# A change to a kernel

A Trainium2 kernel in raw Bass. Each change is traced through the code before it is run; then its result is given, and at the end why.

## The inputs

From the reference program:

~~~python
kernel_name = 'mk_early_fusion_embed_d1_tok_img768_r4_3b362c'
~~~

The reference program's inputs, by name, type and shape:

~~~text
x: float32 [8, 3, 128, 128]
x_txt: int32 [8, 128]
itok_BS_0_4999: int32 [8, 128]
mask_BS_i0_1: int32 [8, 128]
pos_BS: int32 [8, 128]
L0_tok_patch_w: float32 [192, 3, 16, 16]
L0_tok_patch_b: float32 [192]
L0_tok_ln_g: float32 [192]
L0_tok_ln_b: float32 [192]
L0_tok_qkv_w: float32 [192, 576]
L0_tok_qkv_b: float32 [576]
L0_tok_proj_w: float32 [192, 192]
L0_tok_proj_b: float32 [192]
L0_tok_ff1_w: float32 [192, 768]
L0_tok_ff1_b: float32 [768]
L0_tok_ff2_w: float32 [768, 192]
L0_tok_ff2_b: float32 [192]
L0_txt_word_table: float32 [30522, 192]
L0_txt_domain_table: float32 [1250, 128]
L0_txt_pos_table: float32 [128, 192]
L0_txt_type_table: float32 [2, 192]
L0_txt_proj_w: float32 [192, 128]
L0_txt_proj_b: float32 [192]
L0_txt_ln_gamma: float32 [192]
L0_txt_ln_beta: float32 [192]
L0_attn_ln1_g: float32 [192]
L0_attn_ln1_b: float32 [192]
L0_attn_attn_qkv_w: float32 [192, 576]
L0_attn_attn_qkv_b: float32 [576]
L0_attn_attn_proj_w: float32 [192, 192]
L0_attn_attn_proj_b: float32 [192]
L0_attn_ssm_qkv_w: float32 [192, 576]
L0_attn_ssm_qkv_b: float32 [576]
L0_attn_ssm_out_w: float32 [192, 192]
L0_attn_ssm_out_b: float32 [192]
L0_attn_ssm_ln_g: float32 [192]
L0_attn_ssm_ln_b: float32 [192]
L0_attn_out_w: float32 [192, 192]
L0_attn_out_b: float32 [192]
L0_attn_mlp_w1: float32 [192, 768]
L0_attn_mlp_b1: float32 [768]
L0_attn_mlp_w2: float32 [768, 192]
L0_attn_mlp_b2: float32 [192]
L0_attn_lnm_g: float32 [192]
L0_attn_lnm_b: float32 [192]
L0_ffn_gate_w: float32 [16, 192]
L0_ffn_shared_wg: float32 [2, 192, 768]
L0_ffn_shared_wu: float32 [2, 192, 768]
L0_ffn_shared_wd: float32 [2, 768, 192]
L0_ffn_wg: float32 [16, 192, 768]
L0_ffn_wu: float32 [16, 192, 768]
L0_ffn_wd: float32 [16, 768, 192]
~~~

## The kernel

This version passes the check below. Parts that the changes do not touch are left out, as marked.

~~~python
import numpy as np
import concourse.bass as bass
from concourse import mybir
from contextlib import ExitStack
F32 = mybir.dt.float32
I32 = mybir.dt.int32
U32 = mybir.dt.uint32
ALU = mybir.AluOpType
ACT = mybir.ActivationFunctionType
AX = mybir.AxisListType
B = 8
IMG = 64
TXT = 128
L = IMG + TXT
D = 192
DM = 128
DR = D - DM
REST = (slice(DR, DM), slice(0, DR))
FF = 768
FM = FF // 128
NH, DH = 12, 16
HG = NH // 4
NI = B * IMG
IT = NI // 128
PAIRS = B // 2
PT = 2 * L
TP = PT // 128
NT = PAIRS * TP
NTOK = B * L
# ... lines 30 to 32 left out
RF = TOPK * NTOK // 128
# ... lines 34 to 36 left out
FR = RF // RR
# ... lines 38 to 46 left out
GROUPS = PAIRS * HG
HP = NH // 2
TURNED_HEADS = [4 * (k % HG) + k // HG for k in list(range(0, NH, 2)) + list(range(1, NH, 2))]
WARM = 18
VB0 = 4 * HP * DH
VA, V2A, VT, V2T, VI = range(5)
VB = 5
UP_BANKS = (5, 6, 7, 5, 6, 7)
DOWN_BANKS = (7, 5, 6)
CHUNKS = ((0, 0), (1, 0), (0, 1), (1, 1), (0, 2), (1, 2))
EARLY = 4
COLS = {}
_c = 0
for _name, _n in [("tok_ln_g", 2), ("tok_ln_b", 2), ("tok_ff1_b", FM), ("tok_ff2_b", 2), ("tok_q_b", HG),
                  ("tok_k_b", HG), ("tok_v_b", 2), ("tok_proj_b", 2), ("ln1_g", 2), ("ln1_b", 2), ("q_b", 3), ("k_b", 3),
                  ("attn_proj_b", 2), ("ssm_ln_g", 2), ("ssm_ln_b", 2),
                  ("lnm_g", 2), ("lnm_b", 2), ("mlp_b1", FM), ("iota", 1), ("kind", 1)]:
    COLS[_name] = _c
    _c += _n
NCOL = _c
ROWS = {}
_c = 0
# ... lines 69 to 72 left out
def build(nc, a, out):
    ctx = ExitStack()
    with ctx:
# ... lines 76 to 79 left out
        ident = sb("ident", [128, 128])
        ones = sb("ones", [1, 512])
        cols = sb("cols", [128, NCOL])
# ... lines 83 to 109 left out
        minus_half = sb("minus_half", [128, 4])
# ... lines 111 to 114 left out
        h_sb = sb("h_sb", [128, IT + B, D])
# ... lines 116 to 119 left out
        earlier = sb("earlier", [128, 128])
# ... lines 121 to 124 left out
        st_in = sb("st_in", [128, IT + B, 6])
        mv_in = sb("mv_in", [128, IT + B, 2])
        ve_in = sb("ve_in", [128, IT + B])
        rs_in = sb("rs_in", [128, IT + B])
# ... lines 129 to 131 left out
        PS = ctx.enter_context(nc.psum_tensor("PS", [128, 8, 512], F32))
# ... lines 133 to 143 left out
        names = """patch_mm a_ve a_rs a_z a_zT a_x a_ff1 a_h a_ff2 a_y a_mm a_q a_k a_vmm a_v a_pb a_s a_sub a_exp
            a_pT a_ptc a_o a_on a_oT a_at a_pj a_x1 a_hmm h_img
            t_hot t_dT t_dc t_pm t_rd t_ve t_rs t_z t_g h_txt
            p_ve1 p_rs1 p_x p_ve2 p_rs2 p_z p_zT p_xn
# ... lines 148 to 155 left out
        S = {n: sem(n) for n in names}
        scr = ExitStack()
        def tb(name, shape, dt=F32):
            return scr.enter_context(nc.sbuf_tensor(name, shape, dt))
# ... lines 160 to 165 left out
        y1T = tb("y1T", [128, 2, NI])
        words = tb("words", [128, B, D])
        aTA = tb("aTA", [128, 2, NI])
        ptA = tb("ptA", [128, HP, 128])
        w_patch = tb("w_patch", [128, FM, D])
        patches = tb("patches", [128, FM, NI])
        place = tb("place", [128, B * TXT], I32)
        place_hot = tb("place_hot", [128, B, TXT])
        kind = tb("kind", [2, B * TXT], I32)
        kind_hot = tb("kind_hot", [2, B, TXT])
        dom = tb("dom", [128, B, 128])
        w_txt = tb("w_txt", [128, D])
        w_pos = tb("w_pos", [128, D])
        w_kind = tb("w_kind", [2, D])
        b_kind = tb("b_kind", [2, D])
        domT = tb("domT", [128, B, 128])
        w_tqk = tb("w_tqk", [128, HG, 3, 128])
        w_tv = tb("w_tv", [128, 2, D])
        pe_tab = tb("pe_tab", [128, 2, IMG])
        gam_txt = tb("gam_txt", [128, D])
        bet_txt = tb("bet_txt", [128, D])
        tq = tb("tq", [128, HG, NI])
        tk = tb("tk", [128, HG, NI])
        pA = tb("pA", [128, 2, NH, IMG])
        zA = tb("zA", [128, IT, D])
        oA = tb("oA", [128, IT, D])
        tv = tb("tv", [128, B, HP, DH + 1])
        mxA = tb("mxA", [128, NH])
        rcA = tb("rcA", [128, NH])
        pb2 = tb("pb2", [128, 2])
        ids = tb("ids", [128, 2, B], I32)
        mvT = tb("mvT", [128, B, 2])
        veT = tb("veT", [128, B])
        rsT = tb("rsT", [128, B])
        stT = tb("stT", [128, 6])
# ... lines 201 to 210 left out
        va = tb2("va", [128, 2 * 2 * VB * NH, HS])
# ... lines 212 to 233 left out
        before = tb3("before", [128, NT, E_R])
# ... lines 235 to 268 left out
        def col(name, i=0, n=128):
            return cols[0:n, COLS[name] + i:COLS[name] + i + 1]
        def row(name, n=D):
            return rows[0:1, ROWS[name]:ROWS[name] + n]
        def values_at(p, s, kind, lo=0, hi=128, n=DH, count=1):
            at = (((p % 2) * 2 + s) * VB + kind) * NH
            return va[lo:hi, at:at + count * NH, 0:n]
        def first_rows(p, kind, at):
            o = (p % 2) * 2 * VB * NH
            v = va[at:at + 1, o:o + 2 * VB * NH, 0:DH].rearrange("p (s k) e -> p s k e", s=2)
            return v[:, :, kind * NH:kind * NH + NH, :]
        def project_place(p, k):
            return k if p == 0 or k == 2 else 1 - k
        def normal_at(t):
            p, k = divmod(t, TP)
            return p if k == 0 else IT + 2 * p + k - 1
        def head_rows(g, r, linear):
            first = (32 * (r // 2) if not linear else 64 + 32 * (r // 2)) if g == 2 else 64 * g + 32 * (r // 2)
            return slice(first, first + 32), 2 if g == 2 else (1 if linear else 0)
# ... lines 288 to 307 left out
        def slots_of(r, k):
            first = [r * FR + k] if k < FR else [r * 2 + RF, r * 2 + (RF + 1)]
            return [slice(i, i + 1) if isinstance(i, int) else bass.ds(i, 1) for i in first]
# ... lines 311 to 321 left out
        def _(sp):
            for dst, name in ((w_patch, "w_patch"), (patches, "patches")):
                sp.dma_start(dst[:, :, :], a[name]).then_inc(ld_patch, 16)
            for dst, name in ((ident, "ident"), (cols, "cols"), (rows, "rows")):
                sp.dma_start(dst[:, :], a[name]).then_inc(ld_const, 16)
            sp.dma_start(place[:, :], a["place"].broadcast_to([128, B * TXT])).then_inc(ld_txt, 16)
            sp.dma_start(kind[:, :], a["kind"].broadcast_to([2, B * TXT])).then_inc(ld_txt, 16)
# ... lines 329 to 332 left out
            for dst, name in ((pe_tab, "pe_tab"), (w_tff2, "w_tff2"), (w_tv, "w_tv"), (w_tproj, "w_tproj")):
# ... lines 334 to 349 left out
            sp.dma_start(x_slots.rearrange("(i p) d -> p i d", p=128),
                         zeros[:, :].rearrange("p (o d) -> p o d", o=1).broadcast_to([128, RT, D])).then_inc(S["zeroed"], 16)
# ... lines 352 to 371 left out
            for i in range(NT):
                sp.wait_ge(S["o_done"], i + 1)
                p, t = divmod(i, TP)
                if t == 0:
                    for k in range(2):
                        sp.dma_start(out[2 * p + k, 0:IMG, :], acc[IMG * k:IMG * k + IMG, i, :]).then_inc(stored, 16)
                else:
                    sp.dma_start(out[2 * p + t - 1, IMG:L, :], acc[:, i, :]).then_inc(stored, 16)
            sp.wait_ge(stored, 16 * 2 * B)
        @block.gpsimd
        def _(pool):
            pool.dma_start(ids[:, :, :], a["ids"]).then_inc(ld_idx, 16)
            pool.memset(ones[:, :], 1.0).then_inc(set_up, 1)
            pool.memset(minus_half[:, :], -0.5).then_inc(set_up, 1)
# ... lines 386 to 388 left out
            pool.memset(tv[:, :, :, DH:DH + 1], 1.0).then_inc(set_up, 1)
            def fetch(dst, table, j):
                for b in range(B):
# ... lines 392 to 395 left out
            fetch(dom, "domain_table", 0)
            for i in range(IT):
                pool.wait_ge(S["a_ve"], i + 1)
                pool.tensor_tensor(rs[:, i:i + 1], ve[:, i:i + 1], minus_half[:, 0:1], ALU.pow).then_inc(S["a_rs"], 1)
            fetch(words, "word_table", 1)
            def text_gain(b):
                pool.wait_ge(S["t_z"], b + 1)
                pool.tensor_tensor(words[:, b, :], words[:, b, :], gam_txt[:, :], ALU.mult).then_inc(S["t_g"], 1)
# ... lines 404 to 415 stand in the diff
            pool.memset(sm[:, :, :], NEG).then_inc(set_up, 1)
            pool.memset(pb[:, :, :, SQ:PT], 0.0)
# ... lines 418 to 434 stand in the diff
                pool.tensor_tensor(rs[:, 0:TP], ve[:, 0:TP], minus_half[:, 0:TP], ALU.pow).then_inc(S[r], 1)
            def phi(p, k):
                at = 4 * p + k + 1
                chunk = 1 + k // 2
                half = slice(0, 128) if k < 2 else slice(DR, 128)
                n = half.stop - half.start
                e = ee[half, k % 2, :]
# ... lines 442 to 445 left out
                pool.tensor_tensor(carrier_p[half, :], minus_half[half, 0:1], minus_half[half, 1:2], ALU.add)
# ... lines 447 to 449 left out
                if k % 2:
                    pool.tensor_tensor(km[half, chunk, :], km[half, chunk, :], e, ALU.add).then_inc(S["phi"], 1)
                else:
                    pool.tensor_tensor(rt[half, :], rt[half, :], e, ALU.add).then_inc(S["phi_s"], 1)
                    pool.wait_ge(S["phi_s"], 2 * p + k // 2 + 1)
                    for odd in range(2):
                        ins = pool.tensor_tensor(qm[half, odd, chunk, :], rt[half, :],
                                                 parity[half, 2 + odd:3 + odd].broadcast_to([n, PT]), ALU.mult)
# ... lines 458 to 465 left out
            for q in range(PAIRS + 1):
# ... lines 467 to 479 left out
                if q == 0:
                    pool.wait_ge(S["p_z"], B + IT)
                    pool.tensor_tensor(h_sb[:, :, :], h_sb[:, :, :],
                                       b_m2[:, :].rearrange("p (o d) -> p o d", o=1).broadcast_to([128, NT, D]), ALU.add
                                       ).then_inc(S["pool_step"], 1)
                    pool.wait_ge(S["fold_v"], 1)
                    pool.tensor_tensor(acc[:, :, :], acc[:, :, :],
                                       const[:, :].rearrange("p (o d) -> p o d", o=1).broadcast_to([128, NT, D]), ALU.add
                                       ).then_inc(S["pool_step"], 1)
                    pool.wait_ge(S["pool_step"], 1)
                else:
# ... lines 491 to 493 left out
                    pool.tensor_tensor(hx[:, 1:TP, :], h_sb[:, IT + 2 * p:IT + 2 * p + 2, :], res[:, 1:TP, :], ALU.add
# ... lines 495 to 525 left out
        def _(act):
            act.wait_ge(ld_const, 48)
            act.wait_ge(set_up, 2)
            act.activation(carrier_a[:, 13:14], minus_half[:, 0:1], ACT.Gelu_apprx_tanh)
            for k in range(2):
                act.wait_ge(S["t_dT"], k + 1)
                act.activation(domT[:, 4 * k:4 * k + 4, :], PS[:, 6 + k, :].rearrange("p (b t) -> p b t", b=4), ACT.Copy).then_inc(S["t_dc"], 1)
            def gelu_tanh(base):
                for m in range(FM):
                    bank = m % 4 if base == 0 else 2 + m % 4
                    act.wait_ge(S["a_ff1"], base + m + 1)
                    act.activation(h1T[:, m, :], PS[:, bank, :], ACT.Gelu_apprx_tanh, bias=col("tok_ff1_b", m)
                                   ).then_inc(S["a_h"], 1)
            gelu_tanh(0)
            act.wait_ge(S["a_ff2"], 2)
            act.activation(y1T[:, 1, :], PS[:, 5, :], ACT.Identity, bias=col("tok_ff2_b", 1)).then_inc(S["a_y"], 1)
            for g in range(HG):
# ... lines 543 to 567 stand in the diff
                for c in range(2):
                    seqs = X[:, c, :].rearrange("p (b s) -> p b s", s=L)
                    ins = act.activation(seqs[:, 4 * n:4 * n + 4, IMG:L], PS[:, c, :].rearrange("p (b s) -> p b s", b=4),
                                         ACT.Identity, bias=col("ln1_b", c), scale=col("ln1_g", c))
                ins.then_inc(S["p_xn"], 1)
            def images_out(i, n, banks):
                act.wait_ge(S["p_zT"], 2 + min(i, 1) + 1)
                for c in range(2):
                    seqs = X[:, c, :].rearrange("p (b s) -> p b s", s=L)
                    ins = act.activation(seqs[:, 2 * i:2 * i + 2 * n, 0:IMG], PS[:, banks[c], 0:128 * n].rearrange("p (b s) -> p b s", s=IMG),
# ... lines 578 to 587 left out
            def keys_out(chunk, bank, rows):
                act.activation(km[rows, chunk, :], PS[rows, bank, 0:PT], ACT.Identity, bias=cols[rows, COLS["k_b"] + chunk:COLS["k_b"] + chunk + 1]
                               ).then_inc(S["k_out"], 1)
            def exponents(p, k, bank, rows):
                c = COLS["q_b" if k % 2 == 0 else "k_b"] + 1 + k // 2
# ... lines 593 to 596 left out
                act.activation(ee[rows, k % 2, :], PS[rows, bank, 0:PT], ACT.Exp, bias=cols[rows, c:c + 1]).then_inc(S["phi_e"], 1)
            def project_out(p, k, banks):
# ... lines 599 to 603 left out
                elif k == 1:
                    exponents(p, 0, a, slice(0, 128))
                    exponents(p, 1, b, slice(0, 128))
                else:
                    keys_out(2, b, slice(0, DR))
                    even_queries(p, 2, a, slice(0, DR))
                    exponents(p, 2, a, slice(DR, 128))
                    exponents(p, 3, b, slice(DR, 128))
            def weights_out(u, hh):
# ... lines 613 to 615 left out
                act.activation(pts[:, hh, :], PS[:, 2, 0:PT], ACT.Copy).then_inc(S["pT_out"], 1)
            def weights(u, hh):
# ... lines 618 to 620 left out
                for t, at in enumerate((slice(0, 128), slice(128, 256), slice(256, SQ + 1))):
                    e = act.activation(pb[:, u % 2, hh, at], sm[:, hh, at], ACT.Exp, bias=nm[:, hh, t:t + 1])
                e.then_inc(S["exp_out"], 1)
            def group_out(G, y):
# ... lines 625 to 627 left out
                act.activation(o_raw[:, y, :], PS[:, 3 + y, 0:PT], ACT.Copy).then_inc(S[("o_soft", "o_lin")[y]], 1)
            def attention_out(p):
# ... lines 630 to 633 left out
                act.activation(aoX[:, 1, :], flat[:, 0:2 * PT], ACT.Copy).then_inc(S["aT_out"], 1)
                act.activation(aoX[:, 0, 0:PT], flat[:, 2 * PT:3 * PT], ACT.Copy).then_inc(S["aT_out"], 1)
                act.activation(mix[DR:128, :], flat[DR:128, 3 * PT:4 * PT], ACT.Copy).then_inc(S["aT_out"], 1)
            def linear_turned(p):
                act.wait_ge(S["z1_mm"], p + 1)
                act.activation(zX[:, 1, :], PS[:, 7, 0:PT], ACT.Copy).then_inc(S["z1_out"], 1)
                act.activation(mix[0:DR, :], PS[0:DR, 6, 0:PT], ACT.Copy).then_inc(S["z1_out"], 1)
# ... lines 641 to 651 left out
            def inputs_turned(p):
                act.wait_ge(S["c_x3T"], p + 1)
                act.activation(X[:, :, PT * p:PT * p + PT], PS[:, 6:8, 0:PT], ACT.Copy).then_inc(S["c_x3s"], 1)
            def step(q, j):
# ... lines 656 to 659 left out
                if j == 4 and q >= 1:
                    act.activation(carrier_a[:, 2 * p + 1:2 * p + 2], minus_half[:, 0:1], ACT.Exp)
                if j == 1 and q == 0:
                    act.wait_ge(S["fold_mm"], 2)
                    act.activation(w_po[:, 0, :], PS[:, 5, 0:D], ACT.Copy).then_inc(S["fold_a"], 1)
                    act.activation(w_po[DR:128, 2, :], PS[DR:128, 6, 0:D], ACT.Copy).then_inc(S["fold_a"], 1)
                elif j == 1:
                    attention_out(p)
                elif j == 2 and q >= 1:
# ... lines 669 to 672 left out
                if j == 0 and q < PAIRS:
                    act.wait_ge(S["su_mm"], q + 1)
                    act.activation(first_rows(q, VI, CH), PS[CH:CH + 1, 7, 0:2 * D].rearrange("p (s h e) -> p s h e", s=2, e=DH), ACT.Copy
                                   ).then_inc(S["vi_row"], 1)
                elif j == 4 and q + 1 < PAIRS:
                    project_out(q + 1, 1, (5, 6))
                elif j == 5 and q + 1 < PAIRS:
# ... lines 680 to 702 left out
            def silu(first, last):
                for n in range(first, last + 1):
# ... lines 705 to 708 left out
            def silu_loop(first, rounds):
                with act.Fori(0, rounds) as r:
                    for k in range(2):
                        act.wait_ge(S["e_up"], r * 2 + (first + k + 1))
                        act.wait_ge(S["e_gu"], r * 2 + (first + k - 1))
                        act.activation(sg[:, (first + k) % 2, :], PS[:, (first + k) % 2, :], ACT.Silu).then_inc(S["e_sg"], 1)
            def table_of(function, place):
                act.activation(carrier_a[:, place:place + 1], minus_half[:, 0:1], function)
# ... lines 717 to 734 left out
            table_of(ACT.Exp, 11)
            act.wait_ge(S["c_ls"], 1)
            act.activation(lg[:, :, :], lg[:, :, :], ACT.Exp).then_inc(S["c_ex"], 1)
# ... lines 738 to 741 left out
            def tokens_out(i, j):
                act.wait_ge(S["r_xT"], i + 1)
                act.activation(xt[:, j, :, :], PS[:, 6 + j, 0:2 * 128].rearrange("p (c t) -> p c t", c=2), ACT.Copy
                               ).then_inc(S["r_xe"], 1)
            def results_out(i, n, j):
# ... lines 747 to 749 left out
                act.activation(ys[:, j, :], PS[:, 4 + j, 0:D], ACT.Copy).then_inc(S["r_ye"], 1)
# ... lines 751 to 772 left out
        def _(dve):
# ... lines 774 to 787 left out
            dve.tensor_scalar(phi_b[:, :], cols[:, COLS["q_b"]:COLS["q_b"] + 6], 1e-4, None, ALU.add)
            for i in range(IT):
                dve.wait_ge(S["patch_mm"], i + 1)
                statistics(PS[:, i, 0:D], i, 1e-5, st[:, 0, :], mv, ve).then_inc(S["a_ve"], 1)
            for i in range(IT):
# ... lines 793 to 803 left out
            dve.wait_ge(S["a_zT"], IT)
            for c in range(2):
                dve.scalar_tensor_tensor(xT[:, c, :].rearrange("p (b s) -> p b s", s=IMG),
                                         PS[:, 4 + c, :].rearrange("p (b s) -> p b s", s=IMG), col("tok_ln_g", c),
                                         pe_tab[:, c:c + 1, :].broadcast_to([128, B, IMG]), ALU.mult, ALU.add).then_inc(S["a_x"], 1)
            def text_sum(b):
# ... lines 810 to 812 left out
                dve.tensor_tensor(words[:, b, :], PS[:, 6 + b // 2 % 2, D * (b % 2):D * (b % 2) + D], words[:, b, :], ALU.add
                                  ).then_inc(S["t_rd"], 1)
                dve.wait_ge(S["t_rd"], b + 1)
# ... lines 816 to 818 left out
                dve.tensor_scalar(words[:, b, :], words[:, b, :], mvT[:, b, 0:1], rsT[:, b:b + 1], ALU.subtract, ALU.mult
                                  ).then_inc(S["t_z"], 1)
            def text_sums(*seqs):
                for b in seqs:
                    text_sum(b)
            def text_norms(*seqs):
                for b in seqs:
                    text_norm(b)
# ... lines 827 to 843 stand in the diff
                dve.tensor_tensor(pA[:, i % 2, :, :].rearrange("p (r g) k -> p r g k", r=4), sc,
                                  mxA[:, :].rearrange("p (r g o) -> p r g o", r=4, o=1).broadcast_to([128, 4, HG, IMG]),
                                  ALU.subtract).then_inc(S["a_sub"], 1)
            def tile_of(t):
                return TP * t if t < IT else TP * ((t - IT) // 2) + 1 + (t - IT) % 2
            def z_in(t):
                return zA[:, t, :] if t < IT else words[:, t - IT, :]
            def norm_statistics(src, tiles, done):
                for t in tiles:
                    ins = dve.bn_stats(st_in[:, t, :], src(t))
                link(ins, True)
                for t in tiles:
                    ins = dve.bn_aggr(mv_in[:, t, :], st_in[:, t, :])
                link(ins)
                at = slice(tiles[0], tiles[-1] + 1)
                dve.tensor_scalar(ve_in[:, at], mv_in[:, at, 1], 1e-5, None, ALU.add).then_inc(S[done], 1)
            def norm_apply(src, dst, tiles, n, ready, done):
                dve.wait_ge(S[ready], n + 1)
                for t in tiles:
                    dve.tensor_scalar(dst(t), src(t), mv_in[:, t, 0:1], rs_in[:, t:t + 1], ALU.subtract, ALU.mult
                                      ).then_inc(S[done], 1)
            def in_h(t):
# ... lines 866 to 905 stand in the diff
                    k = (i * VB + kind_of) * NH
                    dve.memset(va[at:at + 1, k:k + NH, DH:DH + 1], n)
                k = (i * VB + V2T) * NH
                dve.memset(va[0:CH, k:k + NH, 0:DH + 1], 0.0)
            dve.wait_ge(ld_attn, 15 * 16)
            link(dve.tensor_scalar(q_be[:, :], cols[:, COLS["q_b"]:COLS["q_b"] + 3], parity[:, 0:1], None, ALU.mult))
            dve.tensor_tensor(const_b[:, :], cols[:, COLS["attn_proj_b"]:COLS["attn_proj_b"] + 2],
                              cols[:, COLS["ssm_ln_b"]:COLS["ssm_ln_b"] + 2], ALU.add).then_inc(S["set_b"], 1)
            dve.wait_ge(S["set_b"], 1)
# ... lines 915 to 931 stand in the diff
                if 1 <= i <= IT:
                    image_norm(i - 1)
                if i >= 2:
                    image_last_norm(i - 2)
            def odd_queries(chunk, bank, rows):
                c = COLS["q_b"] + chunk
                dve.tensor_scalar(qm[rows, 1, chunk, :], PS[rows, bank, 0:PT], cols[rows, c:c + 1], parity[rows, 1:2],
# ... lines 939 to 945 left out
            def project_out(p, k, banks):
# ... lines 947 to 951 left out
                elif k == 1:
# ... lines 953 to 955 left out
                else:
                    odd_queries(2, a, slice(0, DR))
                    phi_linear(p, 2, a, slice(DR, 128))
                    dve.wait_ge(S["pj_mm"], at + 2)
                    phi_linear(p, 3, b, slice(DR, 128))
            def values_out(p, s, banks):
                bias = b_v[:, :].rearrange("p (k e) -> p k e", e=DH)
                head, tail = banks
                dve.wait_ge(S["v_mm"], 4 * p + 2 * s + 1)
                dve.tensor_tensor(values_at(p, s, VA, count=2), PS[:, head, 0:2 * D].rearrange("p (k e) -> p k e", e=DH), bias, ALU.add
                                  ).then_inc(S["v_out"], 1)
                dve.wait_ge(S["v_mm"], 4 * p + 2 * s + 2)
                dve.tensor_tensor(values_at(p, s, VT), PS[:, tail, 0:D].rearrange("p (k e) -> p k e", e=DH), bias[:, 0:NH, :], ALU.add)
                dve.tensor_tensor(values_at(p, s, V2T, CH), PS[CH:128, tail, D:2 * D].rearrange("p (k e) -> p k e", e=DH),
                                  bias[CH:128, NH:2 * NH, :], ALU.add).then_inc(S["v_out"], 1)
# ... lines 971 to 986 left out
            def in_acc(p):
                return lambda t: acc[:, TP * p + t, :]
            def heads_out(G):
                dve.wait_ge(S["oT_mm"], G + 1)
                o = PS[:, 0:2, :].rearrange("p a b -> p (a b)")[:, 0:6 * 128].rearrange("p (k e) -> p k e", e=HS)
                link(dve.tensor_tensor(rd[:, :], o[:, :, DH], eps_sum[:, :], ALU.add))
# ... lines 993 to 996 left out
                dve.tensor_tensor(oN[:, :, 64 * g:64 * g + 64].rearrange("p k (r e) -> p k r e", e=DH),
                                  o[:, :, 0:DH].rearrange("p (k r) e -> p k r e", r=4),
                                  rd[:, :].rearrange("p (k r o) -> p k r o", r=4, o=1).broadcast_to([128, 6, 4, DH]), ALU.mult
# ... lines 1000 to 1002 left out
            def state_read(p):
# ... lines 1004 to 1006 left out
                dve.tensor_tensor(res[:, :, :], PS[:, 5:8, 0:D],
                                  b_so[:, :].rearrange("p (o d) -> p o d", o=1).broadcast_to([128, TP, D]), ALU.add
# ... lines 1009 to 1022 left out
            def step(q, j):
                u, p = UNITS * q + j, q - 1
                if q < PAIRS:
# ... lines 1026 to 1029 left out
                    dve.copy_predicated(sm[:, :, 0:SQ], keep[:, :].rearrange("p (o k) -> p o k", o=1).broadcast_to([128, 2, SQ]),
# ... lines 1031 to 1035 left out
                if j == 0 and q < PAIRS:
                    dve.wait_ge(S["su_mm"], q + 1)
                    for kind, bank in ((VA, 7), (VT, 6)):
                        v = first_rows(q, kind, 0)
                        dve.tensor_tensor(v, PS[0:1, bank, 0:2 * D].rearrange("p (s h e) -> p s h e", s=2, e=DH), v, ALU.add
                                          ).then_inc(S["v_row"], 1)
                elif j == 1 and q == 0:
                    dve.wait_ge(S["fold_mm"], 3)
                    dve.tensor_copy(const[:, :], PS[:, 7, 0:D]).then_inc(S["fold_v"], 1)
                elif j == 3:
# ... lines 1046 to 1049 left out
                elif j == 4 and q + 1 < PAIRS:
                    project_out(q + 1, 1, (5, 6))
                elif j == 5:
                    if q >= 1:
                        normalised(in_acc(p), in_h_of(p), p, "c_rs3", "c_x3")
# ... lines 1055 to 1138 left out
            for k in range(TOPK):
                top, first, hot = r1[:, 2 + k, :], r1[:, 0, :], chosen[:, k, :, :]
# ... lines 1141 to 1191 left out
            link(dve.tensor_tensor(passed[:, :, :], to_all(ends_row[0:1, :], SLOTS),
                                   slot_no[:, :].rearrange("p (i o) -> p i o", o=1).broadcast_to([1, SLOTS, 2 * E_R]), ALU.is_le))
# ... lines 1194 to 1234 left out
        def _(pe):
# ... lines 1236 to 1239 left out
            def turn_split(low, high, src):
                pe.transpose(low, src[:, 0:DM], ident[:, :])
                return pe.transpose(high, src[:, DR:D], ident[:, :])
# ... lines 1243 to 1247 left out
            for i in range(IT):
                accumulate(PS[:, i, 0:D], [(patches[:, j, 128 * i:128 * i + 128], w_patch[:, j, :]) for j in range(FM)]
                           + [(ones[:, 0:128], row("patch_b"))]).then_inc(S["patch_mm"], 1)
            for k in range(2):
                pe.wait_ge(gathered[k], 64)
                for b in range(4):
                    mm = pe.transpose(PS[:, 6 + k, 128 * b:128 * b + 128], dom[:, 4 * k + b, :], ident[:, :])
                mm.then_inc(S["t_dT"], 1)
            for i in range(IT):
                pe.wait_ge(S["a_z"], i + 1)
                at = slice(128 * i, 128 * i + 128)
                turn_split(PS[:, 4, at], PS[:, 5, at], zA[:, i, :]).then_inc(S["a_zT"], 1)
            def text_terms(k):
                if k < 2:
                    pe.wait_ge(S["t_dc"], k + 1)
                    pe.wait_ge(S["t_hot"], 1)
                    pe.wait_ge(ld_txt, 8 * 16)
                else:
                    pe.wait_ge(S["t_rd"], 2 * k - 2)
                for b in (2 * k, 2 * k + 1):
                    mm = accumulate(PS[:, 6 + k % 2, D * (b % 2):D * (b % 2) + D],
                                    [(domT[:, b, :], w_txt[:, :]), (place_hot[:, b, :], w_pos[:, :]), (kind_hot[:, b, :], w_kind[:, :])])
                mm.then_inc(S["t_pm"], 1)
            def in_pairs(w, k, x, a, b, done):
                pe.matmul(PS[:, a, :], w[:, k, 0, :], x[:, 0, :], start=True, stop=False, skip_group_check=True)
                pe.matmul(PS[:, b, :], w[:, k, 1, :], x[:, 1, :], start=True, stop=False, skip_group_check=True)
                pe.matmul(PS[:, a, :], w[DR:128, k, 2, :], x[DR:128, 1, :], start=False, stop=True, skip_group_check=True
                          ).then_inc(S[done], 1)
                pe.matmul(PS[:, b, :], w[0:DR, k, 2, :], x[0:DR, 0, :], start=False, stop=True, skip_group_check=True
# ... lines 1277 to 1282 left out
            text_terms(0)
            pe.wait_ge(ld_tok, 7 * 16)
            pe.wait_ge(S["a_x"], 2)
            tok_up(xT, 0, 0)
            for m in range(FM):
                pe.wait_ge(S["a_h"], m + 1)
                for c in range(2):
                    mm = pe.matmul(PS[:, 4 + c, :], w_tff2[:, m, DR * c:DR * c + 128], h1T[:, m, :], start=(m == 0), stop=(m == FM - 1),
                                   skip_group_check=True)
# ... lines 1292 to 1300 stand in the diff
            for c in range(2):
                pe.matmul(PS[:, 4 + c, VB0:VB0 + 1], w_tproj[:, c, :], col("tok_v_b", c), start=True, stop=False,
                          skip_group_check=True)
            for c, rows_c in enumerate(REST):
# ... lines 1305 to 1367 stand in the diff
            for c, rows_c in enumerate(REST):
                pe.matmul(PS[:, 2 + c, :], w_tproj[rows_c, 2, :], aTA[rows_c, 1 - c, :], start=False, stop=True, skip_group_check=True
                          ).then_inc(S["a_pj"], 1)
            def turn_text(n):
                pe.wait_ge(S["p_z"], 4 * n + 4)
                if n >= 1:
                    pe.wait_ge(S["p_xn"], n)
                for b in range(4 * n, 4 * n + 4):
                    at = slice(128 * (b % 4), 128 * (b % 4) + 128)
                    mm = turn_split(PS[:, 0, at], PS[:, 1, at], words[:, b, :])
                mm.then_inc(S["p_zT"], 1)
            pe.wait_ge(S["a_x1"], 2)
            tok_up(y1T, FM, 2)
            turn_text(0)
            for i in range(IT):
# ... lines 1383 to 1389 left out
                pe.matmul(PS[:, 6 + i % 2, 0:128], y1T[:, 0, at], ident[:, :], start=False, stop=False, skip_group_check=True)
                pe.matmul(PS[:, 6 + i % 2, 128:D], y1T[DR:128, 1, at], ident[DR:128, DR:128], start=False, stop=True, skip_group_check=True
# ... lines 1392 to 1394 left out
            def turn_images(first, last, banks):
                for i in range(first, last + 1):
                    pe.wait_ge(S["p_z"], B + i + 1)
                    at = slice(128 * (i - first), 128 * (i - first) + 128)
                    mm = turn_split(PS[:, banks[0], at], PS[:, banks[1], at], zA[:, i, :])
# ... lines 1400 to 1402 left out
            def project(p, k, banks, between=None):
# ... lines 1404 to 1409 left out
                pe.matmul(PS[:, a, 0:PT], w_qk[DR:128, k, 2, :], X[DR:128, 1, at], start=False, stop=True, skip_group_check=True
                          ).then_inc(S["pj_mm"], 1)
                pe.matmul(PS[:, b, 0:PT], w_qk[0:DR, k, 2, :], X[0:DR, 0, at], start=False, stop=True, skip_group_check=True
                          ).then_inc(S["pj_mm"], 1)
            def project_values(p, s, banks):
                a, b = banks
                first = PT * p + L * s
                head, tail = slice(first, first + 128), slice(first + CH, first + L)
                pe.matmul(PS[:, a, 0:2 * D], X[:, 0, head], w_v[:, 0, :], start=True, stop=False, skip_group_check=True)
                pe.matmul(PS[:, b, 0:2 * D], X[:, 1, tail], w_v[:, 1, :], start=True, stop=False, skip_group_check=True)
                pe.matmul(PS[:, a, 0:2 * D], X[DR:128, 1, head], w_v[DR:128, 2, :], start=False, stop=True, skip_group_check=True
                          ).then_inc(S["v_mm"], 1)
                pe.matmul(PS[:, b, 0:2 * D], X[0:DR, 0, tail], w_v[0:DR, 2, :], start=False, stop=True, skip_group_check=True
# ... lines 1423 to 1433 left out
            def scores(q, j):
                g, odd = divmod(j, 2)
                first = PT * q
# ... lines 1437 to 1450 left out
            def linear_scores(q, j):
                g, s = divmod(j, 2)
                first = L * s
                for r in (0, 2, 1, 3):
                    rows, chunk = head_rows(g, r, True)
                    pe.matmul(PS[:, r // 2, L * (r % 2):L * (r % 2) + 128], km[rows, chunk, first:first + 128],
                              qm[rows, r % 2, chunk, first + CH:first + L], start=True, stop=True)
                for c in (0, 2):
                    for r in (0, 2, 1, 3):
                        rows, chunk = head_rows(g, r, True)
                        at = slice(first + CH * c, first + CH * c + CH)
# ... lines 1462 to 1464 left out
            def turn_weights(u, hh):
# ... lines 1466 to 1468 left out
                for t in range(TP):
                    at = slice(128 * t, 128 * t + 128)
                    mm = pe.transpose(PS[:, 2, at], pb[:, u % 2, hh, at], ident[:, :])
# ... lines 1472 to 1784 left out
            def turn_tokens(n, j):
                pe.wait_ge(S[f"r_x{j}"], n * 16 + 16)
                turn_split(PS[:, 6 + j, 0:128], PS[:, 6 + j, 128:256], xs[:, j, :]).then_inc(S["r_xT"], 1)
# ... lines 1788 to 1896 left out
    tqkv, tb = i["L0_tok_qkv_w"], i["L0_tok_qkv_b"]
# ... lines 1898 to 1978 left out
~~~

## The check

Each version is built for the chip and then run in the instruction-level simulator with its race detector on. The run must end, and the outputs must be finite and agree with the reference within bounds. A version can fail by a data race, a semaphore race, a deadlock, NaN or inf, wrong values, a read of memory that it has not written, or a refusal by the build. The simulator fills memory that was never written with NaN and refuses most reads of bytes that still belong to an earlier tile. The race detector takes semaphore waits and drains, with what follows from them, as order. Queue order serves between TensorE's matmuls and transposes, except in the row-tile case below; on another engine it does not order a compute instruction's write after an earlier compute instruction's read, whatever the distance. It also counts as data races, when nothing orders them, two engines on one PSUM bank and 32-partition quadrant, reads included; two matmuls from different row tiles of one tiling mode into one bank and quadrant; and two Pool instructions in which different Q7 cores both read or both write the same 16 partitions, the cores being counted from each operand's start partition. A wait on an engine's compute instruction covers its earlier compute instructions. Most reads of SBUF or PSUM bytes last written under another tensor's name are refused, padding included.

## Change 1, to the kernel above

~~~diff
--- before.py
+++ after.py
@@ -404,12 +404,30 @@
                 pool.wait_ge(S["t_g"], b + 1)
                 pool.tensor_tensor(h_sb[:, IT + b, :], words[:, b, :], bet_txt[:, :], ALU.add).then_inc(S["h_txt"], 1)
             pool.wait_ge(ld_txt, 8 * 16)
-            for b in range(B):
+            def text_power(b):
                 pool.wait_ge(S["t_ve"], b + 1)
                 pool.tensor_tensor(rsT[:, b:b + 1], veT[:, b:b + 1], minus_half[:, 0:1], ALU.pow).then_inc(S["t_rs"], 1)
-                if b >= 1:
-                    text_gain(b - 1)
-            text_gain(B - 1)
+            def norm_power(n, k, tiles):
+                pool.wait_ge(S[f"p_ve{k}"], n + 1)
+                pool.tensor_tensor(rs_in[:, tiles], ve_in[:, tiles], minus_half[:, 0:1].broadcast_to([128, tiles.stop - tiles.start]),
+                                   ALU.pow).then_inc(S[f"p_rs{k}"], 1)
+            first_half, second_half = slice(IT, IT + B // 2), slice(IT + B // 2, IT + B)
+            for b in range(4):
+                text_power(b)
+            text_gain(0)
+            text_gain(1)
+            text_power(4)
+            text_power(5)
+            text_gain(2)
+            text_gain(3)
+            text_gain(4)
+            norm_power(0, 1, first_half)
+            text_gain(5)
+            text_power(6)
+            text_power(7)
+            text_gain(6)
+            text_gain(7)
+            norm_power(0, 2, first_half)
             pool.wait_ge(S["t_pm"], 4)
             pool.memset(va[:, :, DH:DH + 1], 1.0)
             pool.memset(va[:, :, DH + 1:HS], 0.0).then_inc(set_up, 1)
@@ -418,17 +436,13 @@
             for y, eps in enumerate((0.0, 1e-4)):
                 ins = pool.memset(eps_sum[:, 12 * y:12 * y + 12], eps)
             ins.then_inc(set_up, 1)
-            def norm_power(n, k, tiles):
-                pool.wait_ge(S[f"p_ve{k}"], n + 1)
-                pool.tensor_tensor(rs_in[:, tiles], ve_in[:, tiles], minus_half[:, 0:1].broadcast_to([128, tiles.stop - tiles.start]),
-                                   ALU.pow).then_inc(S[f"p_rs{k}"], 1)
-            norm_power(0, 1, slice(IT, IT + B))
-            norm_power(0, 2, slice(IT, IT + B))
+            norm_power(1, 1, second_half)
+            norm_power(1, 2, second_half)
             for i in range(IT + 1):
                 if i < IT:
-                    norm_power(1 + i, 1, slice(i, i + 1))
+                    norm_power(2 + i, 1, slice(i, i + 1))
                 if i >= 1:
-                    norm_power(i, 2, slice(i - 1, i))
+                    norm_power(1 + i, 2, slice(i - 1, i))
             pool.wait_ge(ld_attn, 15 * 16)
             def deviations(v, r, n):
                 pool.wait_ge(S[v], n + 1)
@@ -543,25 +557,37 @@
                 act.wait_ge(S["a_mm"], 2 * g + 2)
                 act.activation(tk[:, g, :], PS[:, (2 * g) % 4 + 1, :], ACT.Identity, bias=col("tok_k_b", g)).then_inc(S["a_k"], 1)
             act.activation(carrier_a[:, 14:15], minus_half[:, 0:1], ACT.Exp)
-            for k in range(2):
+            def image_values_out(k):
                 act.wait_ge(S["a_vmm"], k + 1)
                 act.activation(tv[:, 4 * k:4 * k + 4, :, 0:DH], PS[:, 4 + k, 0:VB0].rearrange("p (w k e) -> p w k e", w=4, e=DH), ACT.Copy
                                ).then_inc(S["a_v"], 1)
-            def outputs_out(i):
-                act.wait_ge(S["a_oT"], i + 1)
-                act.activation(aTA[:, :, 128 * i:128 * i + 128], PS[:, 7, 256:512].rearrange("p (c t) -> p c t", c=2),
-                               ACT.Copy).then_inc(S["a_at"], 1)
-            for i in range(IT):
+            def image_exponents(i):
                 act.wait_ge(S["a_sub"], i + 1)
                 act.activation(pA[:, i % 2, :, :], pA[:, i % 2, :, :], ACT.Exp).then_inc(S["a_exp"], 1)
+            def image_weights_out(i):
                 act.wait_ge(S["a_pT"], i + 1)
                 if i >= 1:
                     act.wait_ge(S["a_o"], i)
                 act.activation(ptA[:, :, :].rearrange("p h q -> p (h q)"),
                                PS[:, 4:6, :].rearrange("p a b -> p (a b)")[:, 0:HP * 128], ACT.Copy).then_inc(S["a_ptc"], 1)
-                if i >= 1:
-                    outputs_out(i - 1)
-            outputs_out(IT - 1)
+            def outputs_out(i):
+                act.wait_ge(S["a_oT"], i + 1)
+                act.activation(aTA[:, :, 128 * i:128 * i + 128], PS[:, 7, 256:512].rearrange("p (c t) -> p c t", c=2),
+                               ACT.Copy).then_inc(S["a_at"], 1)
+            image_values_out(0)
+            image_exponents(0)
+            image_values_out(1)
+            image_weights_out(0)
+            image_exponents(1)
+            image_weights_out(1)
+            image_exponents(2)
+            outputs_out(0)
+            image_weights_out(2)
+            image_exponents(3)
+            outputs_out(1)
+            image_weights_out(3)
+            outputs_out(2)
+            outputs_out(3)
             act.activation(carrier_a[:, 15:16], minus_half[:, 0:1], ACT.Gelu_apprx_tanh)
             def text_out(n):
                 act.wait_ge(S["p_zT"], n + 1)
@@ -827,17 +853,13 @@
             text_sums(0, 1)
             dve.wait_ge(S["a_ff2"], 1)
             dve.tensor_scalar(y1T[:, 0, :], PS[:, 4, :], col("tok_ff2_b", 0), None, ALU.add).then_inc(S["a_y"], 1)
-            text_sums(2, 3)
-            text_norms(0, 1)
-            for g in range(HG):
+            def image_queries(g):
                 dve.wait_ge(S["a_mm"], 2 * g + 1)
                 dve.tensor_scalar(tq[:, g, :], PS[:, (2 * g) % 4, :], col("tok_q_b", g), DH ** -0.5, ALU.add, ALU.mult
                                   ).then_inc(S["a_q"], 1)
-            text_sums(4, 5)
-            text_norms(2, 3)
             def less_maximum(i):
                 dve.wait_ge(S["a_s"], i + 1)
-                sc = PS[:, 0:4, 0:HG * IMG].rearrange("p r (g k) -> p r g k", k=IMG)
+                sc = PS[:, 0:4, HG * IMG * (i % 2):HG * IMG * (i % 2 + 1)].rearrange("p r (g k) -> p r g k", k=IMG)
                 link(dve.reduce_max(mxA[:, :].rearrange("p (r g) -> p r g", r=4), sc, AX.X))
                 if i >= 2:
                     dve.wait_ge(S["a_pT"], i - 1)
@@ -866,40 +888,57 @@
                 return h_sb[:, t, :]
             def in_acc(t):
                 return acc[:, tile_of(t), :]
-            text_tiles = range(IT, IT + B)
-            less_maximum(0)
-            text_sums(6, 7)
-            dve.wait_ge(S["a_pb"], 2)
-            dve.wait_ge(S["a_v"], 2)
-            dve.tensor_tensor(pb2[:, :], PS[:, 4:6, VB0], cols[:, COLS["tok_proj_b"]:COLS["tok_proj_b"] + 2], ALU.add
-                              ).then_inc(S["a_pb"], 1)
-            for i in range(IT):
-                if i + 1 < IT:
-                    dve.wait_ge(S["a_sub"], i + 1)
-                    less_maximum(i + 1)
-                if i == 0:
-                    text_norms(4, 5, 6, 7)
-                elif i == 1:
-                    dve.wait_ge(S["h_txt"], B)
-                    norm_statistics(in_h, text_tiles, "p_ve1")
-                elif i == 2:
-                    norm_apply(in_h, in_acc, text_tiles, 0, "p_rs1", "p_x")
-                    dve.wait_ge(S["p_x"], B)
-                    norm_statistics(in_acc, text_tiles, "p_ve2")
+            first_half, second_half = range(IT, IT + B // 2), range(IT + B // 2, IT + B)
+            def less_next_maximum(i):
+                dve.wait_ge(S["a_sub"], i)
+                less_maximum(i)
+            def image_outputs(i):
                 dve.wait_ge(S["a_o"], i + 1)
-                o = PS[:, 6:8, 0:HP * (DH + 1)].rearrange("p a (k e) -> p a k e", e=DH + 1)
+                first = HP * (DH + 1) * (i % 2)
+                o = PS[:, 6:8, first:first + HP * (DH + 1)].rearrange("p a (k e) -> p a k e", e=DH + 1)
                 if i >= 1:
                     dve.wait_ge(S["a_on"], i)
                 rc = rcA[:, :].rearrange("p (a k o) -> p a k o", a=2, o=1)
                 link(dve.reciprocal(rc, o[:, :, :, DH:DH + 1]))
                 dve.tensor_tensor(oA[:, i, :].rearrange("p (a k e) -> p a k e", a=2, e=DH), o[:, :, :, 0:DH],
                                   rc.broadcast_to([128, 2, HP, DH]), ALU.mult).then_inc(S["a_on"], 1)
+            text_sums(2, 3)
+            text_norms(0, 1)
+            text_sums(4, 5)
+            text_norms(2, 3)
+            image_queries(0)
+            text_norms(4, 5)
+            image_queries(1)
+            dve.wait_ge(S["h_txt"], B // 2)
+            norm_statistics(in_h, first_half, "p_ve1")
+            text_sums(6, 7)
+            norm_apply(in_h, in_acc, first_half, 0, "p_rs1", "p_x")
+            image_queries(2)
+            dve.wait_ge(S["a_pb"], 2)
+            dve.tensor_tensor(pb2[:, :], PS[:, 4:6, VB0], cols[:, COLS["tok_proj_b"]:COLS["tok_proj_b"] + 2], ALU.add
+                              ).then_inc(S["a_pb"], 1)
+            less_maximum(0)
+            text_norms(6, 7)
+            dve.wait_ge(S["p_x"], B // 2)
+            norm_statistics(in_acc, first_half, "p_ve2")
+            less_next_maximum(1)
+            less_next_maximum(2)
+            image_outputs(0)
+            less_next_maximum(3)
+            image_outputs(1)
+            image_outputs(2)
+            image_outputs(3)
+            norm_apply(in_acc, z_in, first_half, 0, "p_rs2", "p_z")
+            dve.wait_ge(S["h_txt"], B)
+            norm_statistics(in_h, second_half, "p_ve1")
             dve.wait_ge(S["a_pb"], 3)
             for c in range(2):
                 dve.wait_ge(S["a_pj"], c + 1)
                 dve.scalar_tensor_tensor(y1T[:, c, :], PS[:, 2 + c, :], pb2[:, c:c + 1], xT[:, c, :],
                                          ALU.add, ALU.add).then_inc(S["a_x1"], 1)
-            norm_apply(in_acc, z_in, text_tiles, 0, "p_rs2", "p_z")
+            norm_apply(in_h, in_acc, second_half, 1, "p_rs1", "p_x")
+            dve.wait_ge(S["p_x"], B)
+            norm_statistics(in_acc, second_half, "p_ve2")
             dve.wait_ge(set_up, 6)
             for i in range(4):
                 for kind_of, at, n in ((VA, 0, 1.0 + CH), (VT, 0, 1.0 + CH), (VI, CH, 2.0 * CH)):
@@ -915,17 +954,18 @@
             dve.tensor_copy(const_all[:, :, :], const_b[:, :].rearrange("p (c o) -> p c o", o=1).broadcast_to([128, 2, 128]))
             dve.tensor_scalar(w_po[:, 1, :], w_out[:, 1, :], col("ssm_ln_g", 1), None, ALU.mult)
             dve.tensor_scalar(w_po[0:DR, 2, :], w_out[0:DR, 2, :], col("ssm_ln_g", 0, DR), None, ALU.mult).then_inc(S["set_b"], 1)
+            norm_apply(in_acc, z_in, second_half, 1, "p_rs2", "p_z")
             def image_sum(i):
                 dve.wait_ge(S["a_hmm"], i + 1)
                 dve.tensor_tensor(h_sb[:, i, :], PS[:, 6 + i % 2, 0:D], b_ff2[:, :], ALU.add).then_inc(S["h_img"], 1)
                 dve.wait_ge(S["h_img"], i + 1)
                 norm_statistics(in_h, range(i, i + 1), "p_ve1")
             def image_norm(i):
-                norm_apply(in_h, in_acc, range(i, i + 1), 1 + i, "p_rs1", "p_x")
+                norm_apply(in_h, in_acc, range(i, i + 1), 2 + i, "p_rs1", "p_x")
                 dve.wait_ge(S["p_x"], B + i + 1)
                 norm_statistics(in_acc, range(i, i + 1), "p_ve2")
             def image_last_norm(i):
-                norm_apply(in_acc, z_in, range(i, i + 1), 1 + i, "p_rs2", "p_z")
+                norm_apply(in_acc, z_in, range(i, i + 1), 2 + i, "p_rs2", "p_z")
             for i in range(IT + 2):
                 if i < IT:
                     image_sum(i)
@@ -1292,9 +1332,11 @@
                     if m == FM - 1:
                         mm.then_inc(S["a_ff2"], 1)
             text_terms(1)
+            text_terms(2)
             pe.wait_ge(S["a_y"], 2)
             for g in range(HG):
                 if g == 2:
+                    text_terms(3)
                     pe.wait_ge(S["a_q"], 1)
                     pe.wait_ge(S["a_k"], 1)
                 in_pairs(w_tqk, g, y1T, (2 * g) % 4, (2 * g) % 4 + 1, "a_mm")
@@ -1305,63 +1347,80 @@
                 pe.matmul(PS[:, 4 + c, VB0:VB0 + 1], w_tproj[rows_c, 2, :],
                           cols[rows_c, COLS["tok_v_b"] + 1 - c:COLS["tok_v_b"] + 2 - c],
                           start=False, stop=True, skip_group_check=True).then_inc(S["a_pb"], 1)
-            for k in range(2):
-                for w in range(4 * k, 4 * k + 4):
-                    for half in range(2):
-                        pe.matmul(PS[64 * half:64 * half + 64, 4 + k, 96 * (w % 4):96 * (w % 4) + 96], y1T[:, 0, IMG * w:IMG * w + IMG],
-                                  w_tv[:, 0, 96 * half:96 * half + 96], start=(w % 4 == 0), stop=False, skip_group_check=True)
-            for k in range(2):
-                for w in range(4 * k, 4 * k + 4):
-                    for half in range(2):
-                        mm = pe.matmul(PS[64 * half:64 * half + 64, 4 + k, 96 * (w % 4):96 * (w % 4) + 96],
-                                       y1T[DR:128, 1, IMG * w:IMG * w + IMG], w_tv[DR:128, 1, 96 * half:96 * half + 96],
-                                       start=False, stop=True, skip_group_check=True)
-                mm.then_inc(S["a_vmm"], 1)
-            text_terms(2)
+            def img_values():
+                for k in range(2):
+                    for w in range(4 * k, 4 * k + 4):
+                        for half in range(2):
+                            pe.matmul(PS[64 * half:64 * half + 64, 4 + k, 96 * (w % 4):96 * (w % 4) + 96], y1T[:, 0, IMG * w:IMG * w + IMG],
+                                      w_tv[:, 0, 96 * half:96 * half + 96], start=(w % 4 == 0), stop=False, skip_group_check=True)
+                for k in range(2):
+                    for w in range(4 * k, 4 * k + 4):
+                        for half in range(2):
+                            mm = pe.matmul(PS[64 * half:64 * half + 64, 4 + k, 96 * (w % 4):96 * (w % 4) + 96],
+                                           y1T[DR:128, 1, IMG * w:IMG * w + IMG], w_tv[DR:128, 1, 96 * half:96 * half + 96],
+                                           start=False, stop=True, skip_group_check=True)
+                    mm.then_inc(S["a_vmm"], 1)
             def img_scores(i):
-                if i >= 1:
-                    pe.wait_ge(S["a_sub"], i)
+                if i >= 2:
+                    pe.wait_ge(S["a_sub"], i - 1)
+                first = HG * IMG * (i % 2)
                 for w in range(2):
                     at = 128 * i + IMG * w
                     for r in range(4):
                         for g in range(HG):
-                            mm = pe.matmul(PS[IMG * w:IMG * w + IMG, r, IMG * g:IMG * g + IMG],
+                            mm = pe.matmul(PS[IMG * w:IMG * w + IMG, r, first + IMG * g:first + IMG * g + IMG],
                                            tq[32 * r:32 * r + DH, g, at:at + IMG], tk[32 * r:32 * r + DH, g, at:at + IMG],
                                            start=True, stop=True)
                 mm.then_inc(S["a_s"], 1)
             def img_turn_outputs(i):
                 pe.wait_ge(S["a_on"], i + 1)
+                if i >= 1:
+                    pe.wait_ge(S["a_at"], i)
                 turn_split(PS[:, 7, 256:384], PS[:, 7, 384:512], oA[:, i, :]).then_inc(S["a_oT"], 1)
             pe.wait_ge(S["a_q"], HG)
             pe.wait_ge(S["a_k"], HG)
-            img_scores(0)
-            text_terms(3)
-            pe.wait_ge(S["a_v"], 2)
-            pe.wait_ge(S["a_pb"], 3)
-            for i in range(IT):
-                if i + 1 < IT:
-                    img_scores(i + 1)
+            def img_turn_weights(i):
                 pe.wait_ge(S["a_exp"], i + 1)
                 if i >= 1:
                     pe.wait_ge(S["a_ptc"], i)
+                else:
+                    pe.wait_ge(S["a_v"], 2)
+                    pe.wait_ge(S["a_pb"], 3)
                 for k in range(HP):
                     mm = pe.transpose(PS[:, 4 + k // 4, 128 * (k % 4):128 * (k % 4) + 128],
                                       pA[:, i % 2, 2 * k:2 * k + 2, :].rearrange("p h k -> p (h k)"), ident[:, :])
                 mm.then_inc(S["a_pT"], 1)
-                if i >= 1:
-                    img_turn_outputs(i - 1)
-                    pe.wait_ge(S["a_at"], i)
-                else:
+            def img_outputs(i):
+                if i == 0:
                     pe.wait_ge(S["t_rd"], B)
+                elif i >= 2:
+                    pe.wait_ge(S["a_on"], i - 1)
                 pe.wait_ge(S["a_ptc"], i + 1)
+                first = HP * (DH + 1) * (i % 2)
                 for k in range(HP):
                     for w in range(2):
                         for half in range(2):
                             keys = slice(64 * half, 64 * half + 64)
-                            mm = pe.matmul(PS[IMG * w:IMG * w + IMG, 6 + half, (DH + 1) * k:(DH + 1) * (k + 1)],
+                            mm = pe.matmul(PS[IMG * w:IMG * w + IMG, 6 + half, first + (DH + 1) * k:first + (DH + 1) * (k + 1)],
                                            ptA[keys, k, IMG * w:IMG * w + IMG], tv[keys, 2 * i + w, k, :], start=True, stop=True)
                 mm.then_inc(S["a_o"], 1)
-            img_turn_outputs(IT - 1)
+            img_scores(0)
+            img_values()
+            img_scores(1)
+            img_turn_weights(0)
+            img_scores(2)
+            img_outputs(0)
+            img_turn_weights(1)
+            img_scores(3)
+            img_outputs(1)
+            img_turn_outputs(0)
+            img_turn_weights(2)
+            img_outputs(2)
+            img_turn_outputs(1)
+            img_turn_weights(3)
+            img_outputs(3)
+            img_turn_outputs(2)
+            img_turn_outputs(3)
             pe.wait_ge(S["a_at"], IT)
             for c in range(2):
                 pe.matmul(PS[:, 2 + c, :], w_tproj[:, c, :], aTA[:, c, :], start=True, stop=False, skip_group_check=True)
~~~

### Trace

1. Hunks in order.
- Pool, text chain: `text_power`/`text_gain` reordered; `norm_power` split into halves of `rs_in`; waits on `t_ve`, `t_z`, `p_ve1/2`.
- Pool, later: second halves use n=1; image tiles shift to `2 + i` and `1 + i`.
- ACT: image loop unrolled; banks 4, 5, 7; `a_vmm`, `a_sub`, `a_pT`, `a_o`, `a_oT`.
- DVE, `less_maximum`: score columns of banks 0 to 3 alternate by `i % 2`.
- DVE, main block: reordered; `a_v` wait before `pb2` removed; output columns of banks 6, 7 alternate; norms split in halves.
- DVE, tail: second-half `p_z` apply; image counts `2 + i`.
- PE: `text_terms(2)`, `text_terms(3)` moved earlier.
- PE, image attention: `img_scores` waits `a_sub >= i - 1` only for i >= 2; `img_outputs` waits `a_on >= i - 1`; new order; alternating columns.

2. Constants: IT = 512/128 = 4, HG = 3, HP = 6, B = 8. Scores take 192 columns: 0:192 and 192:384, inside 512. Outputs take 6*17 = 102 columns: 0:102 and 102:204; the turned outputs sit at 256:512 of bank 7. All in bounds, dtypes and engines unchanged.

3. Counts of `p_ve1`: first half 1, second half 2, image i gives 3 + i. Pool `norm_power(2 + i, 1, ...)` waits n + 1 = 3 + i. For `p_ve2`: `norm_power(1 + i, 2, slice(i - 1, i))` waits i + 2, and tile i - 1 gives 3 + (i - 1) = i + 2. `p_x` and `p_z` reach 4, then 8, then B + i + 1. The counts agree.

4. Can the text chain deadlock up to the first scores? PE: `text_terms(1)`, then `text_terms(2)` with `t_rd >= 2`, given by `text_sums(0, 1)`, which needs `t_pm >= 1`. Then `a_y >= 2`, from DVE after `a_ff2 >= 1` and from ACT. Groups g=0, 1 follow; `text_terms(3)` waits `t_rd >= 4`, from `text_sums(2, 3)`. DVE `text_norms(0, 1)` needs `t_rs` 1, 2: Pool `text_power(0..3)` needs `t_ve` up to 4, given by `text_sums(2, 3)`. Pool gains 0, 1, powers 4, 5 (after `text_sums(4, 5)`, `t_pm >= 3` already given), gains 2 to 4 after `text_norms(2, 3)` and `(4, 5)`. DVE waits `h_txt >= 4`, met after gain 3. `norm_power(0, 1)` follows gain 4 and `p_ve1 >= 1`. `text_sums(6, 7)` needs `t_pm >= 4`, issued before g=2. `image_queries(2)` needs `a_mm >= 5`: PE needs `a_q >= 1`, `a_k >= 1`, both given. The waits inside `text_sum` and `text_norm` are partly left out (lines 810 to 812, 816 to 818); the printed ones form no cycle.

5. Banks 6, 7 in the text phase. `text_terms(2)` writes bank 6 after `t_rd >= 2`, when both reads of bank 6 are done. `text_terms(3)` writes bank 7 after `t_rd >= 4`. Bank 7's copy `domT` is covered by `t_dc >= 2` in `text_terms(1)`. This closes.

6. Removed wait `dve.wait_ge(S["a_v"], 2)` before the `pb2` read of `PS[:, 4:6, VB0]`. PE order is now: `a_pb` matmuls, waits `a_q >= 3`, `a_k >= 3`, `img_scores(0)`, `img_values()`, which writes banks 4 and 5 on partitions 0:64 and 64:128. DVE order: `image_queries(2)` raises `a_q` to 3, then `dve.wait_ge(S["a_pb"], 2)`, then the read of banks 4, 5 on all partitions. Does PE wait for that read before `img_values`? The read raises `a_pb` to 3; PE waits `a_pb >= 3` only in `img_turn_weights(0)`, after `img_values()`. The wait `a_q >= 3` covers only DVE instructions up to `image_queries(2)`, which precede the read. So PE's write into bank 4, columns 0:96, and DVE's read of bank 4, column 384, are unordered. The Trainium skill's "PSUM — Partial Sum Buffer" states that two engines on one bank and quadrant collide even at disjoint columns, and the check counts it as a data race. ACT's `image_values_out(0)` read of bank 4 waits only `a_vmm >= 1`; its later `a_sub >= 1` wait comes after it, so that read is also unordered against the DVE read. In the old code `a_v >= 2` placed the DVE read after both.

7. Scores, run by hand. Old: `if i >= 1: pe.wait_ge(S["a_sub"], i)`. New: no wait for i = 1. PE: `img_scores(0)` raises `a_s` to 1, `img_values()` has no wait, `img_scores(1)` writes `PS[64w:64w+64, r, 192:384]` for banks 0 to 3, all four quadrants. DVE `less_maximum(0)` waits `a_s >= 1`, then `reduce_max` and the subtract read banks 0 to 3, columns 0:192. No wait stands between `img_scores(0)` and `img_scores(1)` on PE, and DVE's only tie is `a_s >= 1`. The columns differ but bank and quadrant are the same: a second unordered pair. For i = 2, PE waits `a_sub >= 1` (and `a_exp >= 1`), while `less_maximum(1)` may be reading banks 0 to 3; i = 3 waits `a_sub >= 2` against `less_maximum(2)`. The conflict repeats on every trip.

8. Outputs. `img_outputs(1)` has no `a_on` wait; it waits `a_ptc >= 2`, from ACT, which waited `a_o >= 1` and `a_sub >= 2`. DVE's `image_outputs(0)` comes after `less_next_maximum(2)` and is not covered by those; `img_scores(3)` waits only `a_sub >= 2`. So PE writes banks 6, 7 at 102:204 while DVE reads 0:102. `img_turn_outputs(0)` waits `a_on >= 1` and writes bank 7 while `image_outputs(1)` may read it. `img_outputs(2)` writes bank 7 with no `a_at` wait against ACT's `outputs_out(0)`. Three more bank conflicts, all later.

9. Deadlock in the image phase? PE `img_turn_weights(0)` needs `a_exp >= 1`, `a_v >= 2`, `a_pb >= 3`; ACT gives them in order values 0, exponents 0, values 1. DVE `text_norms(6, 7)` needs Pool powers 6, 7, after gain 5, all available. `less_next_maximum(2)` needs `a_s >= 3` and `a_pT >= 1`, given. `image_outputs(0)` needs `a_o >= 1`: ACT `image_weights_out(0)` gives `a_ptc` 1. `less_next_maximum(3)` needs `a_s >= 4`, `a_pT >= 2`: `img_turn_weights(1)` needs `a_exp >= 2`, given. `outputs_out(0)` needs `a_oT >= 1` after `img_outputs(1)`, whose `a_ptc >= 2` came earlier on ACT. The chain runs through; the races of steps 6 and 7 come before any of its later waits.

10. Tail. `pool.wait_ge(set_up...)` counts are unchanged; Pool raises `set_up` before `norm_power(1, 1)`, and after `norm_power(0, 2)`, whose `p_ve2 >= 1` is given early. `turn_text(0)` waits `p_z >= 4`, now the first half, which is what it reads. Nothing fails here.

11. Weighing. Counts and bounds hold and no cycle appears in the printed lines. The first fault met is the `pb2` read of banks 4, 5 against `img_values()` and ACT's copy, with no ordering on any schedule; next is `img_scores(1)` against `less_maximum(0)` in banks 0 to 3; then banks 6, 7. All are two engines on one PSUM bank and quadrant without a semaphore. The forecast is a data race.

Verdict before the run: it fails with a data race (chance of passing: 2 in 100).

### Result

The version failed with a data race.

~~~text
PsumBankConflict: PSUM bank conflict (core 0): PE WRITE(PS) and the earlier DVE READ(PS) both use PSUM bank 4, partitions 0-31, and nothing orders them: the earlier instruction is DVE instruction #93 and engine PE is only synchronized with DVE instructions through #92.
Prior Instruction I-2363 : DVE TensorTensor wait:S[a_pb]>=2 out=[dt.float32@pb2_set:[[2, 128], [1, 2]]] in=[dt.float32@PS_set+2432:[[4096, 128], [512, 2]], dt.float32@cols_set+20:[[50, 128], [1, 2]]] op=AluOpType.add  update:S[a_pb]++1
Current Instruction I-3775 :  PE Matmult out=[dt.float32@PS_set+2048:[[4096, 64], [1, 96]]] in=[dt.float32@w_tv_set:[[384, 128], [1, 96]], dt.float32@y1T_set:[[1024, 128], [1, 64]]] start_tensor_calc=True stop_tensor_calc=False tile_size=(128, 64) tile_position=(0, 0) 
~~~

## Trying a fix

Step 6 found it: DVE #93, I-2363, reads bank 4 for `pb2`, while PE I-3775 is `img_values()` writing there, synchronized only through #92. `img_values()` needs `a_pb >= 3`. Steps 7 and 8 name the same slip in banks 0 to 3, 6 and 7.

~~~diff
--- before.py
+++ after.py
@@ -1349,4 +1349,5 @@
                           start=False, stop=True, skip_group_check=True).then_inc(S["a_pb"], 1)
             def img_values():
+                pe.wait_ge(S["a_pb"], 3)
                 for k in range(2):
                     for w in range(4 * k, 4 * k + 4):
@@ -1362,6 +1363,6 @@
                     mm.then_inc(S["a_vmm"], 1)
             def img_scores(i):
-                if i >= 2:
-                    pe.wait_ge(S["a_sub"], i - 1)
+                if i >= 1:
+                    pe.wait_ge(S["a_sub"], i)
                 first = HG * IMG * (i % 2)
                 for w in range(2):
@@ -1394,6 +1395,6 @@
                 if i == 0:
                     pe.wait_ge(S["t_rd"], B)
-                elif i >= 2:
-                    pe.wait_ge(S["a_on"], i - 1)
+                else:
+                    pe.wait_ge(S["a_at"], i)
                 pe.wait_ge(S["a_ptc"], i + 1)
                 first = HP * (DH + 1) * (i % 2)
@@ -1413,12 +1414,12 @@
             img_turn_weights(1)
             img_scores(3)
+            img_turn_outputs(0)
             img_outputs(1)
-            img_turn_outputs(0)
             img_turn_weights(2)
+            img_turn_outputs(1)
             img_outputs(2)
-            img_turn_outputs(1)
             img_turn_weights(3)
+            img_turn_outputs(2)
             img_outputs(3)
-            img_turn_outputs(2)
             img_turn_outputs(3)
             pe.wait_ge(S["a_at"], IT)
~~~

PE now waits for each DVE or ACT read before rewriting its bank. Turning outputs i - 1 before `img_outputs(i)` lets `a_on`, `a_oT` and `a_at` advance without a cycle, and `a_o` covers the turn before DVE reads. No count changes. The main risk is hidden: `t_pm >= 4` now comes before `img_values()`, and left-out loads or overlapping buffers may likely have relied on the old order. That keeps the chance moderate. Chance of passing: 66 in 100.

The patched version passed the check.

The run passed, the patched version not having been run on a chip. The added `a_pb >= 3` cures the named race; the patch also orders the pairs in banks 0 to 3, 6 and 7, though no run tested those hunks alone. Alternating columns remain, but the overlap of `img_scores(i)` with `less_maximum(i - 1)`, and that of `img_outputs(i)` with `image_outputs(i - 1)`, are given up. The later `a_pb` wait in `img_turn_weights(0)` is now redundant. The forecast's risk from left-out loads was a guess; no failure showed it.

## Why change 1 failed

Before the change, `dve.wait_ge(S["a_v"], 2)` protected these lines: it put the `pb2` read after the value matmuls and ACT's copies. The change deleted it.

The deciding rule stands in the check and in the Trainium skill's "PSUM — Partial Sum Buffer": two engines on one bank and 32-partition quadrant collide even at disjoint columns.

By that page a chip is harmed when the accesses overlap in time: status 1004 and wrong reads; not run on a chip.

The trace in hindsight. The trace's forecast was right, by the right cause. Step 6 decided it: it followed the removed `a_v` wait and saw that `a_q >= 3` does not cover the `pb2` read.

Step 8 ends "Three more bank conflicts, all later"; of the three pairs it names, two are open. Its last pair is ordered, so that claim is false: `img_outputs(2)` waits `a_ptc >= 3`, which `image_weights_out(2)` raises, and `outputs_out(0)` comes before `image_weights_out(2)` on ACT, so the wait covers it.

Step 9 names ACT as the giver of all three counts that `img_turn_weights(0)` needs; `a_pb` reaches 3 on DVE, at the `pb2` read.

Steps 4 and 9 rested partly on left-out waits in `text_sum` and `text_norm`. The failing run stopped at the first conflict, so the pairs of steps 7 and 8 never showed as failures of their own. The patched version orders them and ran to its end, which shows no deadlock there.

To carry over. When a reorder deletes a wait in front of a PSUM read, find the accesses that other engines make to that bank and quadrant, and check that waits order each of them before or after the reading instruction itself. A wait that covers only the instruction in front of the read does not do it. Different columns of one bank do not separate two engines.
